# Causal mask of the self-attention row-maximum pass moved from a TensorE accumulation to a fused VectorE add-and-max

A Trainium2 kernel in raw Bass, reviewed for correctness before it was run.

## The reference

~~~python
import numpy as np
import jax
import jax.numpy as jnp
def _softmax(x, axis=-1):
    return jax.nn.softmax(x, axis=axis)
def _gelu(x):
    return jax.nn.gelu(x, approximate=True)
def _silu(x):
    return jax.nn.silu(x)
def _sigmoid(x):
    return jax.nn.sigmoid(x)
def _layernorm(x, axis=-1, eps=1e-05):
    m = jnp.mean(x, axis=axis, keepdims=True)
    v = jnp.var(x, axis=axis, keepdims=True)
    return (x - m) / jnp.sqrt(v + eps)
def _scatter_add(tgt, idx, src, axis=0):
    return tgt.at[idx].add(src)
def _segment_sum(src, seg, n):
    return jax.ops.segment_sum(src, seg, n)
kernel_name = 'mk_decoder_preln_d1_seqx_r4_24f6f0'
def setup_inputs(seed: int=0):
    np.random.seed(seed)
    _w = jnp.asarray
    def _rec_inputs():
        import jax
        import jax.numpy as jnp
        _rk = jax.random.key(seed)
        x = 7.22e-05 + 1 * jax.random.normal(jax.random.fold_in(_rk, 1), (2, 1024, 256), jnp.float32)
        _lenS = 1024 - jax.random.randint(jax.random.fold_in(_rk, 7), (2,), 0, max(1, 1024 // 4) + 1, jnp.int32)
        _lenS2 = 77 - jax.random.randint(jax.random.fold_in(_rk, 8), (2,), 0, max(1, 77 // 4) + 1, jnp.int32)
        _ctx_1024P = jax.random.normal(jax.random.fold_in(_rk, 11), (2, 16, 256), jnp.float32)
        _ctx_1024c = jax.random.dirichlet(jax.random.fold_in(_rk, 511), 0.3 * jnp.ones((16,), jnp.float32), (2, 77))
        _ctx_1024t = jnp.einsum('bsk,bkd->bsd', _ctx_1024c, _ctx_1024P)
        _ctx_1024t = _ctx_1024t * jax.lax.rsqrt(jnp.mean(jnp.square(_ctx_1024t)) + 1e-12) * 0.953939
        ctx_1024 = 4.13588e-05 + 0.999923 * (_ctx_1024t + 0.3 * jax.random.normal(jax.random.fold_in(_rk, 611), (2, 77, 256), jnp.float32))
        return (x, ctx_1024)
    x, ctx_1024 = _rec_inputs()
    def _L0_attn_setup():
        import jax, jax.numpy as jnp
        import numpy as np
        B, S, D, H = (2, 512, 256, 16)
        HD = D // H
        FF = 1024
        NUM_ITERS = 8
        DT = 0.1
        LN_EPS = 1e-05
        def _ln(x, g, b):
            m = jnp.mean(x, axis=-1, keepdims=True)
            v = jnp.var(x, axis=-1, keepdims=True)
            return (x - m) * jax.lax.rsqrt(v + LN_EPS) * g + b
        def _forward(x, qkv_w, qkv_b, out_w, out_b, g_attn, b_attn, g1, b1, g2, b2, w_ctx, w_x, b_inl, ff_w1, ff_b1, ff_w2, ff_b2):
            b, s, d = x.shape
            xn = _ln(x, g_attn, b_attn)
            qkv = (xn @ qkv_w + qkv_b).reshape(b, s, 3, H, HD)
            qkv = jnp.transpose(qkv, (2, 0, 3, 1, 4))
            q, k, v = (qkv[0], qkv[1], qkv[2])
            scores = jnp.einsum('bhqd,bhkd->bhqk', q, k) / np.sqrt(HD).astype(np.float32)
            causal = jnp.triu(jnp.ones((s, s), dtype=bool), 1)
            scores = jnp.where(causal[None, None], -jnp.inf, scores)
            attn_w = jax.nn.softmax(scores, axis=-1)
            attn = jnp.einsum('bhqk,bhkd->bhqd', attn_w, v)
            attn = jnp.transpose(attn, (0, 2, 1, 3)).reshape(b, s, d)
            attn = attn @ out_w + out_b
            x = x + attn
            ctx = attn.reshape(b * s, d)
            xs = _ln(x, g1, b1).reshape(b * s, d)
            vs = jnp.zeros_like(xs)
            def step(carry, _):
                xs, vs = carry
                u = jnp.tanh(ctx @ w_ctx + xs @ w_x + b_inl)
                vn = vs + DT * (u - xs - vs)
                xn_ = xs + DT * vn
                return ((xn_, vn), None)
            (xs, vs), _ = jax.lax.scan(step, (xs, vs), None, length=NUM_ITERS)
            x = x + xs.reshape(b, s, d)
            h = _ln(x, g2, b2)
            h = jax.nn.gelu(h @ ff_w1 + ff_b1, approximate=False)
            x = x + (h @ ff_w2 + ff_b2)
            return x
        key = jax.random.key(seed)
        ks = jax.random.split(key, 16)
        def xav(k, shape):
            lim = np.sqrt(6.0 / (shape[0] + shape[1]))
            return jax.random.uniform(k, shape, minval=-lim, maxval=lim, dtype=jnp.float32)
        return {'x': jax.random.normal(ks[0], (B, S, D), dtype=jnp.float32), 'qkv_w': xav(ks[1], (D, 3 * D)), 'qkv_b': jnp.zeros((3 * D,), jnp.float32), 'out_w': xav(ks[2], (D, D)), 'out_b': jnp.zeros((D,), jnp.float32), 'g_attn': jnp.ones((D,), jnp.float32), 'b_attn': jnp.zeros((D,), jnp.float32), 'g1': jnp.ones((D,), jnp.float32), 'b1': jnp.zeros((D,), jnp.float32), 'g2': jnp.ones((D,), jnp.float32), 'b2': jnp.zeros((D,), jnp.float32), 'w_ctx': xav(ks[3], (D, D)), 'w_x': xav(ks[4], (D, D)), 'b_inl': jnp.zeros((D,), jnp.float32), 'ff_w1': xav(ks[5], (D, FF)), 'ff_b1': jnp.zeros((FF,), jnp.float32), 'ff_w2': xav(ks[6], (FF, D)), 'ff_b2': jnp.zeros((D,), jnp.float32)}
    _L0_attn_all = _L0_attn_setup()
    _L0_attn_in = {k: v for k, v in _L0_attn_all.items() if k in ('qkv_w', 'qkv_b', 'out_w', 'out_b', 'g_attn', 'b_attn', 'g1', 'b1', 'g2', 'b2', 'w_ctx', 'w_x', 'b_inl', 'ff_w1', 'ff_b1', 'ff_w2', 'ff_b2')}
    del _L0_attn_all
    def _L0_xattn_setup():
        import jax, jax.numpy as jnp
        import numpy as np
        HEADS = 16
        D_MODEL = 256
        D_K = D_MODEL // HEADS
        key = jax.random.key(seed)
        ks = jax.random.split(key, 12)
        B, S = (4, 512)
        scale = 1.0 / np.sqrt(D_MODEL)
        inp = {'q': jax.random.normal(ks[0], (B, S, D_MODEL), jnp.float32), 'k': jax.random.normal(ks[1], (B, S, D_MODEL), jnp.float32), 'v': jax.random.normal(ks[2], (B, S, D_MODEL), jnp.float32), 'Wq': jax.random.normal(ks[3], (D_MODEL, D_MODEL), jnp.float32) * scale, 'bq': jnp.zeros((D_MODEL,), jnp.float32), 'Wk': jax.random.normal(ks[4], (D_MODEL, D_MODEL), jnp.float32) * scale, 'bk': jnp.zeros((D_MODEL,), jnp.float32), 'Wv': jax.random.normal(ks[5], (D_MODEL, D_MODEL), jnp.float32) * scale, 'bv': jnp.zeros((D_MODEL,), jnp.float32), 'Wo': jax.random.normal(ks[6], (D_MODEL, D_MODEL), jnp.float32) * scale, 'bo': jnp.zeros((D_MODEL,), jnp.float32)}
        return inp
    _L0_xattn_all = _L0_xattn_setup()
    _L0_xattn_in = {k: v for k, v in _L0_xattn_all.items() if k in ('Wq', 'bq', 'Wk', 'bk', 'Wv', 'bv', 'Wo', 'bo')}
    del _L0_xattn_all
    def _L0_ffn_setup():
        import jax, jax.numpy as jnp
        import numpy as np
        DIM = 256
        DEPTH = 7
        PAR = 8
        N_NODES = 2 ** (DEPTH + 1) - 1
        WIDTH = PAR * N_NODES
        key = jax.random.key(seed)
        k1, k2, k3, k4 = jax.random.split(key, 4)
        init_k = float(np.sqrt(1.0 / DIM))
        init_k2 = float(np.sqrt(1.0 / ((DEPTH + 1) * PAR)))
        oldx = jax.random.normal(k1, (4, 512, DIM), dtype=jnp.float32)
        W_in = jax.random.uniform(k2, (WIDTH, DIM), jnp.float32, -init_k, init_k)
        b_in = jax.random.uniform(k3, (WIDTH,), jnp.float32, -init_k, init_k)
        W_out = jax.random.uniform(k4, (DIM, WIDTH), jnp.float32, -init_k2, init_k2)
        return {'oldx': oldx, 'W_in': W_in, 'b_in': b_in, 'W_out': W_out}
    _L0_ffn_all = _L0_ffn_setup()
    _L0_ffn_in = {k: v for k, v in _L0_ffn_all.items() if k in ('W_in', 'b_in', 'W_out')}
    del _L0_ffn_all
    return {'x': x, 'ctx_1024': ctx_1024, 'L0_attn_qkv_w': _L0_attn_in['qkv_w'], 'L0_attn_qkv_b': _L0_attn_in['qkv_b'], 'L0_attn_out_w': _L0_attn_in['out_w'], 'L0_attn_out_b': _L0_attn_in['out_b'], 'L0_attn_g_attn': _L0_attn_in['g_attn'], 'L0_attn_b_attn': _L0_attn_in['b_attn'], 'L0_attn_g1': _L0_attn_in['g1'], 'L0_attn_b1': _L0_attn_in['b1'], 'L0_attn_g2': _L0_attn_in['g2'], 'L0_attn_b2': _L0_attn_in['b2'], 'L0_attn_w_ctx': _L0_attn_in['w_ctx'], 'L0_attn_w_x': _L0_attn_in['w_x'], 'L0_attn_b_inl': _L0_attn_in['b_inl'], 'L0_attn_ff_w1': _L0_attn_in['ff_w1'], 'L0_attn_ff_b1': _L0_attn_in['ff_b1'], 'L0_attn_ff_w2': _L0_attn_in['ff_w2'], 'L0_attn_ff_b2': _L0_attn_in['ff_b2'], 'L0_xattn_Wq': _L0_xattn_in['Wq'], 'L0_xattn_bq': _L0_xattn_in['bq'], 'L0_xattn_Wk': _L0_xattn_in['Wk'], 'L0_xattn_bk': _L0_xattn_in['bk'], 'L0_xattn_Wv': _L0_xattn_in['Wv'], 'L0_xattn_bv': _L0_xattn_in['bv'], 'L0_xattn_Wo': _L0_xattn_in['Wo'], 'L0_xattn_bo': _L0_xattn_in['bo'], 'L0_ffn_W_in': _L0_ffn_in['W_in'], 'L0_ffn_b_in': _L0_ffn_in['b_in'], 'L0_ffn_W_out': _L0_ffn_in['W_out']}
def reference(x, ctx_1024, L0_attn_qkv_w, L0_attn_qkv_b, L0_attn_out_w, L0_attn_out_b, L0_attn_g_attn, L0_attn_b_attn, L0_attn_g1, L0_attn_b1, L0_attn_g2, L0_attn_b2, L0_attn_w_ctx, L0_attn_w_x, L0_attn_b_inl, L0_attn_ff_w1, L0_attn_ff_b1, L0_attn_ff_w2, L0_attn_ff_b2, L0_xattn_Wq, L0_xattn_bq, L0_xattn_Wk, L0_xattn_bk, L0_xattn_Wv, L0_xattn_bv, L0_xattn_Wo, L0_xattn_bo, L0_ffn_W_in, L0_ffn_b_in, L0_ffn_W_out):
    import jax
    import jax.numpy as jnp
    def _L0_attn_ref(x, qkv_w, qkv_b, out_w, out_b, g_attn, b_attn, g1, b1, g2, b2, w_ctx, w_x, b_inl, ff_w1, ff_b1, ff_w2, ff_b2):
        import jax, jax.numpy as jnp
        import numpy as np
        B, S, D, H = (2, 512, 256, 16)
        HD = D // H
        FF = 1024
        NUM_ITERS = 8
        DT = 0.1
        LN_EPS = 1e-05
        def _ln(x, g, b):
            m = jnp.mean(x, axis=-1, keepdims=True)
            v = jnp.var(x, axis=-1, keepdims=True)
            return (x - m) * jax.lax.rsqrt(v + LN_EPS) * g + b
        def _forward(x, qkv_w, qkv_b, out_w, out_b, g_attn, b_attn, g1, b1, g2, b2, w_ctx, w_x, b_inl, ff_w1, ff_b1, ff_w2, ff_b2):
            b, s, d = x.shape
            xn = _ln(x, g_attn, b_attn)
            qkv = (xn @ qkv_w + qkv_b).reshape(b, s, 3, H, HD)
            qkv = jnp.transpose(qkv, (2, 0, 3, 1, 4))
            q, k, v = (qkv[0], qkv[1], qkv[2])
            scores = jnp.einsum('bhqd,bhkd->bhqk', q, k) / np.sqrt(HD).astype(np.float32)
            causal = jnp.triu(jnp.ones((s, s), dtype=bool), 1)
            scores = jnp.where(causal[None, None], -jnp.inf, scores)
            attn_w = jax.nn.softmax(scores, axis=-1)
            attn = jnp.einsum('bhqk,bhkd->bhqd', attn_w, v)
            attn = jnp.transpose(attn, (0, 2, 1, 3)).reshape(b, s, d)
            attn = attn @ out_w + out_b
            x = x + attn
            ctx = attn.reshape(b * s, d)
            xs = _ln(x, g1, b1).reshape(b * s, d)
            vs = jnp.zeros_like(xs)
            def step(carry, _):
                xs, vs = carry
                u = jnp.tanh(ctx @ w_ctx + xs @ w_x + b_inl)
                vn = vs + DT * (u - xs - vs)
                xn_ = xs + DT * vn
                return ((xn_, vn), None)
            (xs, vs), _ = jax.lax.scan(step, (xs, vs), None, length=NUM_ITERS)
            x = x + xs.reshape(b, s, d)
            h = _ln(x, g2, b2)
            h = jax.nn.gelu(h @ ff_w1 + ff_b1, approximate=False)
            x = x + (h @ ff_w2 + ff_b2)
            return x
        return _forward(x, qkv_w, qkv_b, out_w, out_b, g_attn, b_attn, g1, b1, g2, b2, w_ctx, w_x, b_inl, ff_w1, ff_b1, ff_w2, ff_b2)
    def _L0_xattn_ref(q, k, v, Wq, bq, Wk, bk, Wv, bv, Wo, bo):
        import jax, jax.numpy as jnp
        import numpy as np
        HEADS = 16
        D_MODEL = 256
        D_K = D_MODEL // HEADS
        B, S, _ = q.shape
        def proj(x, W, b):
            return (x @ W.T + b).reshape(B, -1, HEADS, D_K).transpose(0, 2, 1, 3)
        qh = proj(q, Wq, bq)
        kh = proj(k, Wk, bk)
        vh = proj(v, Wv, bv)
        scores = jnp.einsum('bhsd,bhtd->bhst', qh, kh) / jnp.sqrt(jnp.float32(D_K))
        attn = jax.nn.softmax(scores, axis=-1)
        ctx = jnp.einsum('bhst,bhtd->bhsd', attn, vh)
        concat = ctx.transpose(0, 2, 1, 3).reshape(B, S, D_MODEL)
        return concat @ Wo.T + bo
    def _L0_ffn_ref(oldx, W_in, b_in, W_out):
        import jax, jax.numpy as jnp
        import numpy as np
        DIM = 256
        DEPTH = 7
        PAR = 8
        N_NODES = 2 ** (DEPTH + 1) - 1
        WIDTH = PAR * N_NODES
        x = oldx.reshape(-1, DIM)
        B = x.shape[0]
        logits = x @ W_in.T + b_in
        decisions = (logits > 0).astype(jnp.int32).reshape(B, PAR, N_NODES)
        acts = jax.nn.silu(logits).reshape(B, PAR, N_NODES)
        current = jnp.zeros((B, PAR), dtype=jnp.int32)
        dmap = jax.nn.one_hot(current, N_NODES, dtype=acts.dtype)
        for d in range(DEPTH):
            cur_platform = 2 ** d - 1
            next_platform = 2 ** (d + 1) - 1
            moves = jnp.take_along_axis(decisions, current[..., None], axis=2)[..., 0]
            current = (current - cur_platform) * 2 + moves + next_platform
            dmap = dmap + jax.nn.one_hot(current, N_NODES, dtype=acts.dtype)
        masked = acts * jax.lax.stop_gradient(dmap)
        out = masked.reshape(B, WIDTH) @ W_out.T
        return out.reshape(oldx.shape)
    x = x + _L0_attn_ref(_layernorm(x, axis=-1), L0_attn_qkv_w, L0_attn_qkv_b, L0_attn_out_w, L0_attn_out_b, L0_attn_g_attn, L0_attn_b_attn, L0_attn_g1, L0_attn_b1, L0_attn_g2, L0_attn_b2, L0_attn_w_ctx, L0_attn_w_x, L0_attn_b_inl, L0_attn_ff_w1, L0_attn_ff_b1, L0_attn_ff_w2, L0_attn_ff_b2)
    x = x + _L0_xattn_ref(_layernorm(x, axis=-1), ctx_1024, ctx_1024, L0_xattn_Wq, L0_xattn_bq, L0_xattn_Wk, L0_xattn_bk, L0_xattn_Wv, L0_xattn_bv, L0_xattn_Wo, L0_xattn_bo)
    x = x + _L0_ffn_ref(_layernorm(x, axis=-1), L0_ffn_W_in, L0_ffn_b_in, L0_ffn_W_out)
    return x
_drawn_inputs = setup_inputs
def setup_inputs(seed=0):
    import zlib
    import numpy as np
    out = dict(_drawn_inputs(seed))
    spreads = {'L0_attn_qkv_b': (0.0, 0.1),
     'L0_attn_out_b': (0.0, 0.1),
     'L0_attn_g_attn': (1.0, 0.6),
     'L0_attn_b_attn': (0.0, 0.1),
     'L0_attn_g1': (1.0, 0.2),
     'L0_attn_b1': (0.0, 0.1),
     'L0_attn_g2': (1.0, 0.2),
     'L0_attn_b2': (0.0, 0.341),
     'L0_attn_b_inl': (0.0, 0.8),
     'L0_attn_ff_b1': (0.0, 0.1),
     'L0_attn_ff_b2': (0.0, 0.1),
     'L0_xattn_bq': (0.0, 0.543),
     'L0_xattn_bk': (0.0, 0.8),
     'L0_xattn_bv': (0.0, 0.1),
     'L0_xattn_bo': (0.0, 0.1)}
    factors = {'L0_attn_w_ctx': 3.586, 'L0_ffn_b_in': 2.777}
    for name, (base, spread) in spreads.items():
        noise = np.random.default_rng([zlib.crc32(name.encode()), seed]).standard_normal(out[name].shape)
        drawn = base * np.exp(spread * noise) if base else spread * noise
        out[name] = jnp.asarray(drawn.astype(out[name].dtype))
    for name, factor in factors.items():
        out[name] = (out[name] * factor).astype(out[name].dtype)
    return out
~~~

## The kernel before

This version passed the check below.

Parts that the change does not touch are left out, as marked.

~~~python
from contextlib import ExitStack
import concourse.bass as bass
from concourse import mybir
F32 = mybir.dt.float32
F32R = mybir.dt.float32r
BF16 = mybir.dt.bfloat16
ALU = mybir.AluOpType
ACT = mybir.ActivationFunctionType
AX_X = mybir.AxisListType.X
P = 128
BATCH, SEQ, D = 2, 1024, 256
TOK = BATCH * SEQ
KT = D // P
CH = 512
NCH = TOK // CH
TPC = CH // P
HEADS, HD = 16, 16
CTX = 77
CTXP = 78
FF = 1024
FT = FF // P
NITER, DT = 8, 0.1
WPIECE = (KT * FF + FT * D) // NITER
TREES, DEPTH = 8, 7
NODES = 2 ** (DEPTH + 1) - 1
INNER = 2 ** DEPTH - 1
LEAVES = NODES - INNER
WT = 2 * P * KT + 2 * D
XQUADS = BATCH * KT * 2
XROWS = 3 * 2 * HD
CK = BATCH * CTXP
EPS = 1e-5
SCALE = HD ** -0.5
LEAD = 8
LOW = -1e30
VEC = {}
for _name, _n in [("bqk", 4), ("g_attn", 2), ("b_attn", 2), ("bo", 2), ("g1", 2), ("b1", 2), ("binl", 2),
                  ("g2", 2), ("b2", 2), ("ffb1", FT), ("ffb2", 2), ("xbq", 2), ("xbk", 2), ("xbo", 2),
                  ("eps", 1), ("hmask", P // HD), ("jmask", 2)]:
    VEC[_name] = (sum(n for _, n in VEC.values()), _n)
NVEC = sum(n for _, n in VEC.values())
HT = P // HD
QUADS = HT // 4
ITS = KT * BATCH
def layer(nc, a, out_t):
    r3 = nc.dram_tensor("r3", (ITS, HT, SEQ), F32).ap()
    xr3 = nc.dram_tensor("xr3", (BATCH * KT, HT, SEQ), F32).ap()
    ctx = ExitStack()
    with ctx:
        def sb(name, shape, dt=F32, stack=ctx):
            return stack.enter_context(nc.sbuf_tensor(name, shape, dt))
        def with_low(name, shape, stack=ctx):
            with ExitStack() as low_stack:
                low = sb(f"{name}_lo", shape, F32, low_stack)
            return sb(name, shape, F32, stack), low
        def sem(name):
            return ctx.enter_context(nc.semaphore(name))
        psum = ctx.enter_context(nc.psum_tensor("psum", [P, 8, CH], F32))
        pflat = psum[:].rearrange("p b n -> p (b n)")
        def bank(i, n=CH):
            return psum[:, i, 0:n]
        def tok(t, k, c):
            return t[:, k, bass.ds(c * CH, CH)]
        vec = sb("vec", [P, NVEC])
        mean_w = sb("mean_w", [P, P])
        ident = sb("ident", [P, P])
        ident_b = sb("ident_b", [P, P], BF16)
        caus_f = sb("caus_f", [P, P])
        causal_b = sb("causal_b", [P, P], BF16)
        vbias = sb("vbias", [P, D])
        same_head = caus_f
        b1_scaled = sb("b1_scaled", [P, KT])
        own_part = sb("own_part", [P, HD])
        res = sb("res", [P, KT, TOK])
        nrm, nrm_lo = with_low("nrm", [P, KT, TOK])
        stage = sb("stage", [P, QUADS, SEQ])
        sd = sb("sd", [P, 2, 2, TPC])
        rs = sb("rs", [P, 2, 2, TPC])
        wide = sb("wide", [P, KT, TOK])
        part_max = sb("part_max", [P, 32, SEQ // P])
        row_max = sb("row_max", [P, 32])
        neg_max = sb("neg_max", [32, 2, P], F32R)
        xrow_max = sb("xrow_max", [P, 2, 32])
        s_w3 = ExitStack()
        w3 = sb("w3", [P, KT, 3 * D], F32, s_w3)
        def v_(name, i=0, rows=P):
            at = VEC[name][0] + i
            return vec[0:rows, at:at + 1]
        values = wide[:].rearrange("p k t -> p (k t)").rearrange("p (i t f) -> p i t f", i=ITS, f=P)
        den = wide[:].rearrange("p k t -> p (k t)").rearrange("p (i n) -> p i n", i=ITS)
        scratch = wide
        s_self = ExitStack()
        sums = sb("sums", [P, ITS, SEQ // HD], F32, s_self)
        recip = sb("recip", [P, ITS, SEQ // HD], F32, s_self)
        prob = sb("prob", [P, 2, 2, 2, CH], F32, s_self)
        q2 = sb("q2", [P, 2, 2, SEQ], F32R, s_self)
        nat_hi = sb("nat_hi", [P, 4, SEQ], F32, s_self)
        nat_lo = sb("nat_lo", [P, 4, SEQ], F32, s_self)
        k1 = sb("k1", [P, 2, 4, SEQ], F32R, s_self)
        k2 = sb("k2", [P, 2, 2, 2, SEQ], F32R, s_self)
        vq = sb("vq", [P, 2, SEQ // P, 4, 32], F32, s_self)
        s_self.close()
        s_w3.close()
        s_decide = ExitStack()
        decide = sb("decide", [P, 2, CH], BF16, s_decide)
        s_decide.close()
        kbd = sb("kbd", [P, P // HD, KT * CK], F32R)
        wx4 = sb("wx4", [P, KT, 4 * D])
        sel = sb("sel", [P, 2 * P], BF16)
        xk2 = sb("xk2", [P, 2, KT, 4, CK], F32R)
# ... lines 111 to 230 left out
        SSTEPS, DIAGS = len(self_steps), sum(st[3] for st in self_steps)
        self_units = [(kt, i) for i in range(SEQ // P) for kt in range(i + 1)]
        SUNITS = len(self_units)
# ... lines 234 to 246 left out
        QK_TILES = [(c, t) for c in range(2) for t in (2, 0, 3, 1)] \
# ... lines 248 to 277 left out
        def cols_of(c):
            return slice(c * CH, (c + 1) * CH)
        def rounded(t):
            return t.bitcast(F32R)
        def three(pe, out, w_hi, w_lo, x_hi, x_lo, start, stop):
# ... lines 283 to 295 left out
        STEPS = TREES * NCH
# ... lines 297 to 301 left out
        UNITS = 2 * NCH
# ... lines 303 to 353 left out
        def _(sp):
# ... lines 355 to 359 left out
            def load_k1(n, done, at):
# ... lines 361 to 363 left out
                for h in range(4):
                    rows = slice(64 * qd + HD * h, 64 * qd + HD * h + HD)
                    sp.dma_start(k1[rows, qd, h, at].bitcast(F32), nat_hi[rows, 2 + m, at]).then_inc(done, 16)
            def load_q2k2(n):
                b, m, qd = place(n)
                if n >= 2:
                    sp.wait_ge(st_ps, 2 * SSTEPS * (n - 1))
                for r in range(3):
                    for p in range(2):
                        rows = slice(64 * qd + 32 * p, 64 * qd + 32 * p + 32)
                        sp.dma_start(q2[32 * r:32 * r + 32, qd, p, :].bitcast(F32),
                                     (nat_lo if r == 2 else nat_hi)[rows, m, :]).then_inc(q2k2_in[qd], 16)
                        for j in range(2):
                            rows = slice(64 * qd + 32 * p + HD * j, 64 * qd + 32 * p + HD * j + HD)
                            sp.dma_start(k2[32 * r + HD * j:32 * r + HD * j + HD, qd, p, j, :].bitcast(F32),
                                         (nat_lo if r == 1 else nat_hi)[rows, 2 + m, :]).then_inc(q2k2_in[qd], 16)
            def load_neg_max(n):
                b, m, qd = place(n)
# ... lines 382 to 400 left out
            for j in range(2):
                sp.dma_start(k2[XROWS + j:XROWS + j + 1, :, :, 1 - j, :].rearrange("r a p n -> r (a p) n").bitcast(F32),
                             k1[0:1, 1, :, :].bitcast(F32)).then_inc(keys_one, 16)
            sp.wait_ge(qk_hi, qk_at(0, 2) + 1)
            load_k1(0, k1_first, slice(0, CH))
# ... lines 406 to 479 left out
                        sp.wait_ge(xst_ps, 4 * n)
                    load_q(n + 2, slice(0, SEQ))
                if n >= 1:
                    pack_values(n - 1)
                if n == 5:
                    sp.wait_ge(xq2_in[0], q_loaded(3))
                    load_tree(0)
                if n == 6:
                    load_tree(1)
                if n == 7:
                    sp.wait_ge(xq2_in[1], q_loaded(7))
                    load_tree(2)
            pack_values(XQUADS - 1)
            load_tree(3)
            sp.wait_ge(xpv_ps, 2 * XQUADS)
            for t in (4, 5):
                load_tree(t)
            sp.wait_ge(xo_ps, 2 * KT)
            for t in (6, 7):
                load_tree(t)
            for c in range(NCH - 1):
                sp.wait_ge(tree_out, c + 2)
                sp.dma_start(out_t[:, :, c * CH:(c + 1) * CH], res[:, :, c * CH:(c + 1) * CH]).then_inc(out_st, 16)
            for m in range(KT):
                sp.wait_ge(tree_out, NCH + m + 1)
                sp.dma_start(out_t[:, m, cols_of(NCH - 1)], res[:, m, cols_of(NCH - 1)]).then_inc(out_st, 16)
            sp.wait_ge(out_st, 16 * (NCH + 1))
        @block.gpsimd
        def _(pool):
            pool.memset(part_max[:], -3e38)
            pool.memset(k1[:].bitcast(F32), 0.0).then_inc(zeros_set, 1)
            pool.memset(k2[:].bitcast(F32), 0.0).then_inc(zeros_set, 1)
            pool.wait_ge(zeros_set, 2)
            pool.memset(k2[XROWS:XROWS + 2].bitcast(F32), 1.0).then_inc(ones_set, 1)
            pool.wait_ge(ones_set, 1)
            pool.wait_ge(c_in, 16 * 4)
            pool.tensor_copy(ident_b[:], ident[:])
            pool.tensor_copy(causal_b[:], caus_f[:])
            pool.memset(vq[:], 1.0).then_inc(zeros_set, 1)
            pool.wait_ge(zeros_set, 3)
            pool.memset(q2[XROWS:P].bitcast(F32), 0.0).then_inc(zeros_set, 1)
            pool.wait_ge(zeros_set, 4)
            pool.sem_inc(consts, 1)
            def qk_low(c, t):
                pool.wait_ge(qk_raw, qk_at(c, t) + 1)
                at = slice(c % 2 * CH, (c % 2 + 1) * CH)
                pool.tensor_tensor(nat_lo[:, t, at].bitcast(F32R), nat_lo[:, t, at], nat_hi[:, t, at], ALU.subtract)\
                    .then_inc(qk_lo, 1)
            def copy_values(n):
                b, m, qd = place(n)
                if n >= 2:
                    pool.wait_ge(pv_ps, 2 * (n - 1))
                at = slice(m * P + 64 * qd, m * P + 64 * qd + 64)
                pool.tensor_tensor(vq[:, qd, :, :, 0:HD],
                                   values[:, 2 * b + m, :, 64 * qd:64 * qd + 64].rearrange("p t (h d) -> p t h d", h=4),
                                   vbias[:, at].rearrange("p (o h d) -> p o h d", o=1, h=4)
                                   .to_broadcast([P, SEQ // P, 4, HD]), ALU.add).then_inc(vq_ready, 1)
            for c, t in QK_TILES[:8]:
                qk_low(c, t)
            pool.wait_ge(w_in3, 32)
            pool.wait_ge(v_done, 8)
            copy_values(0)
            for n in range(XQUADS):
                for s, (c, kt, q0, diag, first, last) in enumerate(self_steps):
                    if diag:
                        for p in range(2):
                            pool.wait_ge(prob_ready, 2 * (n * SSTEPS + s) + p + 1)
                            blk = prob[:, s % 2, p, :, q0:q0 + P]
                            pool.affine_select(out=blk, in_=blk, compare_op=ALU.is_ge, fill=0.0, base=0,
                                               pattern=[[0, 2], [1, P]], channel_multiplier=-1)\
                                .then_inc(prob_masked, 1)
                    if s == 4 and n + 1 < XQUADS:
                        copy_values(n + 1)
                    if qk_tile_of(n, s):
# ... lines 554 to 563 left out
            def split_weights(i):
                pool.wait_ge(wt_in[i % 2], 16 * (i // 2) + 16)
                pool.tensor_copy(rounded(hi_of(i)), raw_of(i)).then_inc(wt_h, 1)
                pool.wait_ge(wt_h, i + 1)
                pool.tensor_tensor(rounded(lo_of(i)), raw_of(i), hi_of(i), ALU.subtract).then_inc(wt_l, 1)
            pool.wait_ge(x0_in, 16)
            for c in range(NCH):
                pool.wait_ge(ln3.d_ready, 2 * (ln3.at + c) + 2)
                for m in range(KT):
                    pool.tensor_tensor(res[:, m, cols_of(c)], res[:, m, cols_of(c)], x0[:, m, cols_of(c)], ALU.add)\
                        .then_inc(x0_added, 1)
            pool.wait_ge(xk_hi_s, KT)
            pool.wait_ge(c_ps, UNITS)
            for h in range(P // HD):
                ins = pool.tensor_scalar(kbd[:, h, :].rearrange("p (k n) -> p k n", k=KT), xk_hi, v_("hmask", h),
                                         None, ALU.mult)
            ins.then_inc(zeros_set, 1)
            pool.wait_ge(xk_in, 16 * 12)
            pool.wait_ge(zeros_set, 7)
            for j in range(2):
                ins = pool.tensor_scalar(xk2[0:XROWS + 2, j].rearrange("p m s n -> p (m s) n"),
                                         xk_raw[0:XROWS + 2].rearrange("p m s n -> p (m s) n"),
                                         v_("jmask", j, XROWS + 2), None, ALU.mult)
            ins.then_inc(xkeys, 1)
            pool.wait_ge(xkeys, 2)
            def spread_cross(i):
# ... lines 590 to 593 left out
                pool.dma_start(quot_b[b][:, 1, m, :],
                               xr3[i].rearrange("h (u n) -> h u n", u=1).to_broadcast([HT, HD, SEQ]))\
                    .then_inc(xden_in, 16)
            split_weights(0)
# ... lines 598 to 605 left out
        def _(act):
            for t, n in ((vec[:], "vec"), (ident[:], "ident"), (caus_f[:], "causal"), (mean_w[:], "mean_w")):
                act.dma_start(t, a[n]).then_inc(c_in, 16)
            act.dma_start(vbias[:], a["vbias"]).then_inc(w_in3, 16)
# ... lines 610 to 731 left out
            for n in range(NITER):
# ... lines 733 to 742 left out
                for i in pieces_in(n):
                    act.activation(rounded(wff_hi[:, piece(i)]), wff[:, piece(i)], ACT.Copy).then_inc(wff_h, 1)
            def third_high(c):
                for k in range(KT):
# ... lines 747 to 766 left out
            for c in range(NCH):
                norm, nc = norm_beside(c)
                for m in range(FT + 1):
# ... lines 770 to 774 left out
                    if m > 0:
                        act.wait_ge(gelu, FT * c + m + 4)
                        act.activation(rounded(hid_hi[:, m - 1, :]), hid[:, m - 1, :], ACT.Copy).then_inc(hid_h, 1)
                    if m == 4 and c == 0:
                        third_high(1)
# ... lines 780 to 832 left out
            def tree_high(c):
                act.wait_ge(ln5.out, 2 * c + 2)
                if c >= 2:
                    act.wait_ge(lg_ps, TREES * (c - 1))
                act.activation(rounded(tree_hi[:, c % 2]), nrm[:, :, cols_of(c)], ACT.Copy).then_inc(ln5.hi, 1)
            tree_high(0)
            tree_high(1)
# ... lines 840 to 848 left out
            def high_part(st):
                act.wait_ge(msk_ready, st.g + 1)
                if st.g >= 2:
                    act.wait_ge(out_ps, st.g - 1)
                act.activation(rounded(masked_hi[:, st.buf]), masked[:, st.buf], ACT.Copy).then_inc(msk_h, 1)
            def last_norm(g):
                if g == 6:
# ... lines 856 to 868 left out
        def _(dve):
            def total(L):
                def chunk(c):
                    dve.wait_ge(*((x_in[c], 16) if L.ready is None else (L.ready, L.per * (c + 1) + L.plus)))
                    if L.at + c >= 2:
                        dve.wait_ge(L.mean, L.at + c - 1)
                    dve.tensor_tensor(L.sum_of(0, c), L.src[:, 0, cols_of(c)], L.src[:, 1, cols_of(c)], ALU.add)\
                        .then_inc(L.total, 1)
                return chunk
# ... lines 878 to 884 left out
            def total_squares(L):
                def chunk(c):
                    dve.wait_ge(L.sq, L.at + c + 1)
                    if L.at + c >= 2:
                        dve.wait_ge(L.var, L.at + c - 1)
                    dve.tensor_tensor(L.sum_of(1, c), L.square(c)[:, 0], L.square(c)[:, 1], ALU.add).then_inc(L.sqs, 1)
                return chunk
            def invert(L):
# ... lines 893 to 904 left out
                            dve.scalar_tensor_tensor(at, at, v_(L.gain, k), r, ALU.mult, ALU.mult).then_inc(L.scaled, 1)
                        else:
                            dve.tensor_tensor(at, at, r, ALU.mult).then_inc(L.out, 1)
                return chunk
            dve.wait_ge(c_in, 64)
            dve.tensor_scalar(b1_scaled[:], vec[:, VEC["b1"][0]:VEC["b1"][0] + KT], 1 / (DT * DT), None, ALU.mult)\
                .then_inc(b1_set, 1)
            dve.tensor_reduce(own_part[:], ident[:].rearrange("p (h s) -> p s h", s=HD), AX_X, ALU.add)\
                .then_inc(part_set, 1)
            def invert_first(c):
                r, r2 = rs[:, c % 2, 0, :], rs[:, c % 2, 1, :]
                dve.wait_ge(ln1.sd, c + 1)
                if c >= 2:
                    dve.wait_ge(ln1.bc, c - 1)
                dve.reciprocal(r, sd[:, c % 2, 0, :]).then_inc(xl_ready, 1)
                dve.wait_ge(xl_ready, c + 1)
                dve.tensor_tensor(r2, r, r, ALU.mult).then_inc(r1sq, 1)
                dve.wait_ge(r1sq, c + 1)
                dve.tensor_tensor(sd[:, c % 2, 1, :], r2, bank(ln1.bank(c), TPC), ALU.mult).then_inc(v2, 1)
            def invert_second(c):
                dve.wait_ge(sd2, c + 1)
                dve.reciprocal(rs[:, c % 2, 1, :], sd[:, c % 2, 1, :]).then_inc(ln1.rs, 1)
            def scale_twice(c):
                dve.wait_ge(ln1.bc, c + 1)
                for k in range(KT):
                    at = res[:, k, cols_of(c)]
                    dve.tensor_tensor(at, at, bank(ln1.bank(c)), ALU.mult).then_inc(rs2, 1)
                dve.wait_ge(rs2, 2 * c + 2)
                for k in range(KT):
                    dve.scalar_tensor_tensor(nrm[:, k, cols_of(c)], res[:, k, cols_of(c)], v_("g_attn", k), bank(4),
                                             ALU.mult, ALU.mult).then_inc(ln1.scaled, 1)
            def maximum(n, u):
                kt, i = self_units[u]
                dve.wait_ge(mx_ps, n * SUNITS + u + 1)
                if u == 0 and n >= 1:
                    dve.wait_ge(mx_row, n)
                dve.tensor_reduce(part_max[:].rearrange("q (j p i) k -> q p j i k", j=2, p=2)[:, :, :, i, kt],
                                  bank(5 + unit_slot[n, u] % 3).rearrange("q (p j k) -> q p j k", p=2, j=2),
                                  AX_X, ALU.max).then_inc(mx_free, 1)
            def gather(n):
                dve.wait_ge(mx_free, (n + 1) * SUNITS)
                if n >= 1:
                    dve.wait_ge(mx_turned, n)
                dve.tensor_reduce(row_max[:], part_max[:], AX_X, ALU.max).then_inc(mx_row, 1)
            def negate(n):
                dve.wait_ge(mx_turned, n + 1)
                if n >= 2:
                    dve.wait_ge(neg_in[n % 2], 16 * (n // 2))
                dve.tensor_scalar(neg_max[:, n % 2, :], bank(5 + turn_slot[n] % 3, P)[0:32], -1.0, None, ALU.mult)\
                    .then_inc(mx_neg, 1)
            def invert_sums(i):
                for qd in range(2):
                    dve.wait_ge(sum_in[qd], 16 * (i + 1))
                dve.reciprocal(recip[:, i, :], sums[:, i, :]).then_inc(rec, 1)
            def normalize(c):
                b, at = c // 2, slice(c % 2 * CH, (c % 2 + 1) * CH)
                dve.wait_ge(den_in[b], 16 * KT)
                for qd in range(2):
                    dve.wait_ge(num_in[b][qd], 16 * 4 * KT)
                num = nrm[:, :, cols_of(c)]
                dve.tensor_tensor(num, num, den[:, KT * b:KT * b + KT, at], ALU.mult).then_inc(attn_ready, 1)
            total(ln1)(0)
            center(ln1)(0)
            total(ln1)(1)
            total_squares(ln1)(0)
            center(ln1)(1)
            invert_first(0)
            total_squares(ln1)(1)
            invert_second(0)
            invert_first(1)
            total(ln1)(2)
            scale_twice(0)
            invert_second(1)
# ... lines 978 to 1019 left out
            def add_attention(c):
                dve.wait_ge(ctx_ready, 2 * c + 2)
                at = cols_of(c)
                dve.tensor_tensor(res[:, :, at], attn_o[:, :, at], res[:, :, at], ALU.add).then_inc(res1, 1)
            skewed((normalize_late, 0), (scale(ln2), 5), (invert(ln2), 4), (total_squares(ln2), 3), (center(ln2), 2),
                   (add_attention, 1), (total(ln2), 1))
            def add_state(c):
                for m in range(KT):
                    dve.wait_ge(y_ready, UNITS * NITER + 2 * c + m + 1)
                    at = res[:, m, cols_of(c)]
                    dve.scalar_tensor_tensor(at, nrm[:, m, cols_of(c)], DT * DT, at, ALU.mult, ALU.add).then_inc(res2, 1)
            def third_low(c):
                for k in range(KT):
                    dve.wait_ge(ln3.hi, 2 * c + k + 1)
                    dve.scalar_tensor_tensor(rounded(nrm_lo[:, k, cols_of(c)]), nrm[:, k, cols_of(c)], v_("b2", k),
                                             nrm_hi[:, c, k, :], ALU.add, ALU.subtract).then_inc(ln3.out, 1)
            def advance(n, u):
                now, nxt = state(n)[:, u % 2, unit_at(u)], state(n + 1)[:, u % 2, unit_at(u)]
                dve.wait_ge(u_ready, UNITS * n + u + 1)
                if n == 0:
                    dve.scalar_tensor_tensor(nxt, now, 1 - DT * DT, nxt, ALU.mult, ALU.add).then_inc(y_ready, 1)
                else:
                    dve.wait_ge(lag_ready, UNITS * (n - 1) + u + 1)
                    dve.scalar_tensor_tensor(nxt, lag[:, u % 2, unit_at(u)], DT - 1, nxt, ALU.mult, ALU.add)\
                        .then_inc(y_ready, 1)
            def look_back(n, u):
                dve.wait_ge(y_ready, UNITS * (n + 1) + u + 1)
                dve.scalar_tensor_tensor(lag[:, u % 2, unit_at(u)], state(n + 1)[:, u % 2, unit_at(u)],
                                         -(2 - DT - DT * DT) / (1 - DT), state(n)[:, u % 2, unit_at(u)],
                                         ALU.mult, ALU.add).then_inc(lag_ready, 1)
            def split_low(i):
                dve.wait_ge(wff_h, i + 1)
                dve.tensor_tensor(rounded(wff_lo[:, piece(i)]), wff[:, piece(i)], wff_hi[:, piece(i)], ALU.subtract)\
                    .then_inc(wff_l, 1)
            def context_values():
                dve.wait_ge(xk_hi_s, KT)
                for m in range(KT):
                    dve.scalar_tensor_tensor(xk_lo[:, m, :].bitcast(F32R), context_bank(m), v_("xbk", m),
                                             xk_hi[:, m, :], ALU.add, ALU.subtract).then_inc(xk_free, 1)
                for b in range(BATCH):
                    dve.wait_ge(xv_ps, b + 1)
                    dve.wait_ge(zeros_set, 5)
                    dve.tensor_tensor(xvq[0:CTX, b, :, 0:HD], bank(6 + b, D)[0:CTX].rearrange("p (h d) -> p h d", d=HD),
                                      xvbias[0:CTX, :].rearrange("p (h d) -> p h d", d=HD), ALU.add).then_inc(xv_done, 1)
            for n in range(NITER - 1):
                for c in range(NCH):
# ... lines 1066 to 1090 left out
            def xq_low(c, m):
                dve.wait_ge(xq_hi_s, 2 * c + m + 1)
                dve.scalar_tensor_tensor(rounded(xq_part(c, m, 1)), bank(xq_bank(c)), v_("xbq", m),
                                         xq_part(c, m, 0), ALU.add, ALU.subtract).then_inc(xq_free, 1)
            def cross_max(n, i):
                at = slot_of(n, i)
                dve.wait_ge(xmx_ps, at + 1)
                dve.tensor_reduce(xrow_max[:, n % 2, :].rearrange("q (j p i) -> q p j i", j=2, p=2)[:, :, :, i],
                                  bank(slot_bank(at), 4 * CTXP).rearrange("q (p j k) -> q p j k", p=2, j=2),
                                  AX_X, ALU.max).then_inc(xmx_free, 1)
            def cross_neg(n):
                at = slot_of(n, 8)
# ... lines 1103 to 1107 left out
            for c in range(NCH):
# ... lines 1109 to 1152 left out
                for m in range(KT):
                    at = res[:, m, cols_of(c)]
                    dve.scalar_tensor_tensor(at, bank(4 + m), v_("ffb2", m), at, ALU.add, ALU.add).then_inc(res4, 1)
            def add_cross(c, m):
                dve.wait_ge(xo_ps, 2 * c + m + 1)
                at = res[:, m, cols_of(c)]
                dve.scalar_tensor_tensor(at, bank(xo_bank(c, m)), v_("xbo", m), at, ALU.add, ALU.add).then_inc(res5, 1)
            def invert_cross(i):
                b, m = i // KT, i % KT
# ... lines 1162 to 1171 left out
            def join_heads():
                dve.wait_ge(consts, 1)
                dve.tensor_copy(same_head[:].rearrange("p (h u) -> p h u", u=HD),
                                vec[:, VEC["hmask"][0]:VEC["hmask"][0] + HT].rearrange("p (h u) -> p h u", u=1)
                                .to_broadcast([P, HT, HD])).then_inc(part_set, 1)
            def normalize_part(j):
                c, m = part(j)
# ... lines 1179 to 1254 left out
            def decisions(st):
# ... lines 1256 to 1258 left out
                dve.tensor_scalar(decide[:, st.buf, :], bank(logit_bank(st.g, 0)), wt_bias[:, st.tree, 0:1], 0.0,
                                  ALU.add, ALU.is_gt).then_inc(dec_ready, 1)
            def mask(st):
                dve.wait_ge(cnt_ps, st.g + 1)
                dve.wait_ge(silu_ready, 2 * st.g + 2)
                if st.g >= 2:
                    dve.wait_ge(out_ps, st.g - 1)
                dve.scalar_tensor_tensor(masked[:, st.buf], psum[:, 4:6, :], 0.0, silu[:, st.buf],
                                         ALU.is_equal, ALU.mult).then_inc(msk_ready, 1)
                dve.wait_ge(msk_h, st.g + 1)
                dve.tensor_tensor(rounded(masked_lo[:, st.buf]), masked[:, st.buf], masked_hi[:, st.buf], ALU.subtract)\
                    .then_inc(msk_l, 1)
            def add_out(st):
                if st.tree < TREES - 1:
                    return
                if st.g < STEPS - 1:
                    dve.wait_ge(out_ps, st.g + 1)
                    dve.tensor_tensor(res[:, :, st.at], psum[:, 6:8, :], res[:, :, st.at], ALU.add).then_inc(tree_out, 1)
                    return
                for m in range(KT):
                    dve.wait_ge(out_ps, STEPS + m)
                    dve.tensor_tensor(res[:, m, st.at], bank(6 + m), res[:, m, st.at], ALU.add).then_inc(tree_out, 1)
            def last_norm(g):
                if g == 2:
# ... lines 1283 to 1315 left out
        def _(pe):
            pe.wait_ge(c_in, 64)
            def mean(L):
                def chunk(c):
                    pe.wait_ge(L.total, L.at + c + 1)
                    pe.matmul(bank(L.bank(c)), mean_w[:], L.sum_of(0, c), start=True, stop=True).then_inc(L.mean, 1)
                return chunk
            def variance(L):
                def chunk(c):
                    pe.wait_ge(L.sqs, L.at + c + 1)
                    for t in range(TPC):
                        mm = pe.matmul(bank(L.bank(c))[:, t:t + 1], L.sum_of(1, c)[:, t * P:(t + 1) * P],
                                       mean_w[:, 0:1], start=True, stop=True)
                    mm.then_inc(L.var, 1)
                return chunk
            def spread_out(L):
                def chunk(c):
# ... lines 1333 to 1335 left out
                    for i in range(2 if L is ln1 else 1):
                        for t in range(TPC):
                            mm = pe.matmul(bank((L.bank(c), 4)[i])[:, t * P:(t + 1) * P],
                                           rs[:, c % 2, i, t:t + 1].to_broadcast([P, P]), ident[:],
                                           start=True, stop=True)
                    mm.then_inc(L.bc, 1)
                return chunk
# ... lines 1343 to 1345 left out
                if c < 2:
                    if qk_at(c, t) > 4:
                        pe.wait_ge(qk_raw, qk_at(c, t) - 1)
                else:
                    pe.wait_ge(*slot_free(qk_slot[c, t]))
                for k in range(KT):
                    mm = pe.matmul(qk_bank(c, t), w3[:, k, t * P:(t + 1) * P], nrm[:, k, cols_of(c)],
                                   start=k == 0, stop=k == 1)
                mm.then_inc(qk_ps, 1)
            def values_of(u):
                pe.wait_ge(ln1.out, 2 * NCH)
                if u >= 2:
                    pe.wait_ge(v_done, u - 1)
                for t in range(2):
                    for k in range(KT):
                        at = (2 * u + t) * P
                        mm = pe.matmul(bank(2 + u % 2)[:, t * D:(t + 1) * D], nrm[:, k, at:at + P],
                                       w3[:, k, 2 * D:3 * D], start=k == 0, stop=k == 1)
                mm.then_inc(v_ps, 1)
            def unit(n, u):
                b, m, qd = place(n)
                kt, i = self_units[u]
                at = unit_slot[n, u]
                pe.wait_ge(qk_hi, qk_at(2 * b + i // TPC, m) + 1)
                if n == 0 and u == 0:
                    pe.wait_ge(consts, 1)
                    pe.wait_ge(k1_first, 16 * 4)
                elif n == 0 and i == kt == TPC:
                    pe.wait_ge(k1_in[0], 16 * 4)
                elif u == 0:
                    pe.wait_ge(k1_in[qd], 16 * 4 * (n // 2 + 1))
                if at >= 3:
                    pe.wait_ge(*slot_free(at))
                else:
                    pe.wait_ge(qk_raw, at + 1)
                heads = bank(5 + at % 3).rearrange("q (h k) -> q h k", h=4)
                mm = pe.matmul(heads, rounded(nat_hi[:, m, i * P:(i + 1) * P]), k1[:, qd, :, kt * P:(kt + 1) * P],
                               start=True, stop=i != kt)
                if i == kt:
                    mm = pe.matmul(heads, ident_b[:],
                                   causal_b[:].rearrange("q (h k) -> q h k", h=1).to_broadcast([P, 4, P]),
                                   start=False, stop=True)
                mm.then_inc(mx_ps, 1)
            def turn(n):
                pe.wait_ge(mx_row, n + 1)
                pe.wait_ge(*slot_free(turn_slot[n]))
                pe.transpose(bank(5 + turn_slot[n] % 3, P)[0:32], row_max[:], ident[:]).then_inc(mx_turned, 1)
            def scores(n, s, p):
                b, m, qd = place(n)
                c, kt, q0, diag, first, last = self_steps[s]
                g = n * SSTEPS + s
                if g > 0:
                    pe.wait_ge(prob_ready, 2 * g + p - 1)
                for j in range(2):
                    mm = pe.matmul(bank(2 * p + j)[:, q0:CH], k2[:, qd, p, j, kt * P:(kt + 1) * P],
                                   q2[:, qd, p, c * CH + q0:(c + 1) * CH], start=True, stop=True)
                mm.then_inc(st_ps, 1)
            def weigh(n, s):
                b, m, qd = place(n)
                c, kt, q0, diag, first, last = self_steps[s]
                g = n * SSTEPS + s
                if s == 0:
                    pe.wait_ge(vq_ready, n + 1)
                if first:
                    pe.wait_ge(o_done, 2 * n + c)
                if diag:
                    pe.wait_ge(prob_masked, 2 * (n * DIAGS + sum(st[3] for st in self_steps[:s + 1])))
                pe.wait_ge(prob_ready, 2 * g + 2)
                for h in range(4):
                    mm = pe.matmul(psum[32 * h:32 * h + 32, 4, q0:CH], vq[:, qd, kt, h, :],
                                   prob[:, s % 2, h // 2, h % 2, q0:CH], start=first, stop=last)
                if last:
                    mm.then_inc(pv_ps, 1)
            def ahead(n, s, quarter):
                for at, u in share(n, s, quarter):
                    unit(at, u)
                if turns_after(n, s, quarter):
                    turn(n + 1)
            mean(ln1)(0)
# ... lines 1425 to 1510 left out
            def cross_unit(n, i):
# ... lines 1512 to 1520 left out
                pe.matmul(bank(slot_bank(at), 4 * CTXP).rearrange("q (h k) -> q h k", h=4),
                          rounded(xq_b[b][:, 0, m, i * P:(i + 1) * P]),
                          kbd[:, 4 * qd:4 * qd + 4, m * CK + b * CTXP:m * CK + (b + 1) * CTXP],
                          start=True, stop=True).then_inc(xmx_ps, 1)
            def cross_turn(n):
                at = slot_of(n, 8)
                pe.wait_ge(xmx_free, max(at - 1, slot_of(n, 7) + 1))
                pe.transpose(bank(slot_bank(at), P)[0:32], xrow_max[:, n % 2, :], ident[:]).then_inc(xmx_ps, 1)
            def cross_scores(g, p):
                n, s = g // 2, g % 2
# ... lines 1531 to 1549 left out
            def denominators(j):
# ... lines 1551 to 1557 left out
                pe.matmul(bank(7), same_head[:], quot_b[0][:, 1, m, cols_of(c)],
                          start=True, stop=True).then_inc(xden_ps, 1)
            def cross_project(c, m):
                pe.wait_ge(xattn_ready, (4, 4, 5, 6)[c])
# ... lines 1562 to 1780 left out
INS = ["xT", "vec", "ident", "causal", "mean_w", "wqkv", "vbias", "wo", "wctx", "wx", "wff", "wx4", "wt", "wtb",
       "sel", "ctxT", "xvbias"]
def kernel(**inp):
# ... lines 1784 to 1791 left out
    A, X, T = "L0_attn_", "L0_xattn_", "L0_ffn_"
# ... lines 1793 to 1822 left out
    arrays = {
# ... lines 1824 to 1829 left out
        "vbias": np.tile(qkv_b[None, 2 * D:], (P, 1)),
# ... lines 1831 to 1834 left out
        "sel": sel, "ctxT": tiles(context.T), "xvbias": np.tile(f[X + "bv"][None], (P, 1)),
# ... lines 1836 to 1838 left out
    for n in INS:
        arr = np.ascontiguousarray(arrays[n])
        feed[f"in_{n}"] = arr
        aps[n] = nc.dram_tensor(f"in_{n}", arr.shape, mybir.dt.from_np(arr.dtype), kind="ExternalInput").ap()
    out = nc.dram_tensor("out_t", (P, KT, TOK), F32, kind="ExternalOutput").ap()
# ... lines 1844 to 1847 left out
~~~

## The change

The row-maximum pass used a second bf16 matmul, identity times causal mask, to add the mask to every diagonal score block in PSUM. The new version drops that matmul and its two bf16 constants. VectorE now adds `caus_f` to each head's 128×128 diagonal block and takes the row maximum in one `tensor_tensor_reduce`, whose accumulator lands directly in `part_max`. This takes work off TensorE and removes two set-up copies from the Pool queue; off-diagonal units keep the single `tensor_reduce`.

~~~diff
--- before.py
+++ after.py
@@ -63,15 +63,14 @@
             return t[:, k, bass.ds(c * CH, CH)]
         vec = sb("vec", [P, NVEC])
         mean_w = sb("mean_w", [P, P])
         ident = sb("ident", [P, P])
-        ident_b = sb("ident_b", [P, P], BF16)
         caus_f = sb("caus_f", [P, P])
-        causal_b = sb("causal_b", [P, P], BF16)
         vbias = sb("vbias", [P, D])
         same_head = caus_f
         b1_scaled = sb("b1_scaled", [P, KT])
         own_part = sb("own_part", [P, HD])
+        ordered = sb("ordered", [P, P])
         res = sb("res", [P, KT, TOK])
         nrm, nrm_lo = with_low("nrm", [P, KT, TOK])
         stage = sb("stage", [P, QUADS, SEQ])
         sd = sb("sd", [P, 2, 2, TPC])
@@ -512,10 +511,8 @@
             pool.wait_ge(zeros_set, 2)
             pool.memset(k2[XROWS:XROWS + 2].bitcast(F32), 1.0).then_inc(ones_set, 1)
             pool.wait_ge(ones_set, 1)
             pool.wait_ge(c_in, 16 * 4)
-            pool.tensor_copy(ident_b[:], ident[:])
-            pool.tensor_copy(causal_b[:], caus_f[:])
             pool.memset(vq[:], 1.0).then_inc(zeros_set, 1)
             pool.wait_ge(zeros_set, 3)
             pool.memset(q2[XROWS:P].bitcast(F32), 0.0).then_inc(zeros_set, 1)
             pool.wait_ge(zeros_set, 4)
@@ -937,8 +934,17 @@
                 kt, i = self_units[u]
                 dve.wait_ge(mx_ps, n * SUNITS + u + 1)
                 if u == 0 and n >= 1:
                     dve.wait_ge(mx_row, n)
+                if i == kt:
+                    for p in range(2):
+                        for j in range(2):
+                            at = (2 * p + j) * P
+                            ins = dve.tensor_tensor_reduce(
+                                ordered[:], psum[:, 5 + unit_slot[n, u] % 3, at:at + P], caus_f[:], 1.0, -3e38,
+                                ALU.add, ALU.max, accum_out=part_max[:, 16 * j + 8 * p + i, kt:kt + 1])
+                    ins.then_inc(mx_free, 1)
+                    return
                 dve.tensor_reduce(part_max[:].rearrange("q (j p i) k -> q p j i k", j=2, p=2)[:, :, :, i, kt],
                                   bank(5 + unit_slot[n, u] % 3).rearrange("q (p j k) -> q p j k", p=2, j=2),
                                   AX_X, ALU.max).then_inc(mx_free, 1)
             def gather(n):
@@ -1378,15 +1384,10 @@
                     pe.wait_ge(*slot_free(at))
                 else:
                     pe.wait_ge(qk_raw, at + 1)
                 heads = bank(5 + at % 3).rearrange("q (h k) -> q h k", h=4)
-                mm = pe.matmul(heads, rounded(nat_hi[:, m, i * P:(i + 1) * P]), k1[:, qd, :, kt * P:(kt + 1) * P],
-                               start=True, stop=i != kt)
-                if i == kt:
-                    mm = pe.matmul(heads, ident_b[:],
-                                   causal_b[:].rearrange("q (h k) -> q h k", h=1).to_broadcast([P, 4, P]),
-                                   start=False, stop=True)
-                mm.then_inc(mx_ps, 1)
+                pe.matmul(heads, rounded(nat_hi[:, m, i * P:(i + 1) * P]), k1[:, qd, :, kt * P:(kt + 1) * P],
+                          start=True, stop=True).then_inc(mx_ps, 1)
             def turn(n):
                 pe.wait_ge(mx_row, n + 1)
                 pe.wait_ge(*slot_free(turn_slot[n]))
                 pe.transpose(bank(5 + turn_slot[n] % 3, P)[0:32], row_max[:], ident[:]).then_inc(mx_turned, 1)
~~~

## The check

The check is the build for the chip, then a run in the instruction-level simulator with its race detector on. The run must end, and the outputs must be finite and agree with the reference within bounds. The ways it can end:

A. it passes
B. a data race: two accesses to the same memory (SBUF, PSUM or DRAM) that nothing orders, a PSUM bank conflict among them
C. a semaphore race: a wait that different increments can meet, or an increment or clear that is not ordered with a wait and can change what the wait sees
D. deadlock or hang: instructions wait on each other for ever, whether the build finds the cycle, the simulator stops, or the run times out
E. NaN or inf turns up in an output or on the way
F. wrong values: finite, but they differ from the reference by more than the check allows
G. a read of memory that was never written or still holds another tile's data, or an access out of bounds
H. the build refuses the kernel: no space, an operand or instruction that the hardware rules do not allow, or a check of the builder such as low-precision accumulation
I. the chip stops the program with an error

## The review, before the run

**`ordered`, the new scratch tile (least trusted).** Each diagonal unit issues four `dve.tensor_tensor_reduce(ordered[:], ...)` in a row.
- All four write the same `[P, P]` bytes. None of the first three increments a semaphore, and VectorE waits on nothing between them.
- With 8 diagonal units per quad and 8 quads, that is 256 writes to one buffer.
- Between units, the wait is `dve.wait_ge(mx_ps, ...)`. That is TensorE progress and need not imply that the previous diagonal's last write has finished.
- Nobody reads `ordered`, so values cannot suffer. A detector that wants same-engine accesses ordered by a semaphore would still see write against write.

The surrounding code behaves as if such ordering is required.
- `maximum` waits `mx_row, n` before overwriting `part_max`, which only VectorE's own `gather` read. That is a same-engine write-after-read.
- Pool waits `zeros_set, 2` between `memset(k2[:])` and `memset(k2[XROWS:XROWS + 2])`, a same-engine write-after-write.
- No visible scratch is rewritten by one engine back to back without a wait. Four separate outputs with a wait on reuse, or a wait per write, would close this.

**`part_max`.** The view "q (j p i) k" gives index 16j + 8p + i, and the new `part_max[:, 16 * j + 8 * p + i, kt:kt + 1]` matches. The four columns of a unit are disjoint. Pool's -3e38 fill precedes through `consts` → `unit` → `mx_ps`. `gather` waits for all 36 units, `(n + 1) * SUNITS`. Safe.

**PSUM slots.** The bank is laid out "q (p j k)", and `at = (2 * p + j) * P` matches. `ins.then_inc(mx_free, 1)` sits on the last of four in-order reads, so the count remains one per unit and `slot_free` is unchanged. Pool's `kbd` loop also signals only on its last instruction. Safe.

**`mx_ps`.** Still one increment per unit, now on a matmul with `start=True, stop=True`. There is no leftover open accumulation group. Safe.

**`caus_f`.** It is loaded under `c_in`, and VectorE starts with `dve.wait_ge(c_in, 64)`. It aliases `same_head`, which `join_heads` overwrites waiting only on `consts`. `join_heads` is defined, and so called, after the self-attention part of the VectorE program. The last `gather` has by then waited for all `mx_free` increments, which covers the new reads. Safe.

**Orientation and numerics.** Identity times mask added `causal[q, k]` at partition q, and the new add uses the same partition and column. The diagonal key is always allowed, so each row keeps a finite maximum. -1e30 plus a score does not overflow, and the -3e38 seed is neutral for max. The stabilising maximum should be unchanged.

**Space.** Two bf16 `[P, P]` tiles (256 bytes each per partition) leave and one fp32 tile (512 bytes) arrives, all before `res`. Later offsets do not move.

**Legality.** There is one PSUM input, one SBUF input and an SBUF output, all fp32 and all starting at partition 0. The Trainium skill's PSUM page allows at most one PSUM tensor input for a VectorE instruction, so this fits. Whether the builder and back end accept `tensor_tensor_reduce` with `ALU.add`, `ALU.max` and these positional scalars cannot be settled from the visible code; some risk remains.

**Pool start-up.** Removing two unsignalled copies leaves `zeros_set` and `consts` counts unchanged. `ident_b` and `causal_b` have no remaining visible reader. No new wait creates a cycle.

The open suspicion is the unordered rewriting of `ordered`. The Trainium skill's VectorE page says the pipeline drain does not make same-engine read-after-write safe. It does not say that about write-after-write, so a pass is possible if the detector treats in-order writes of one engine as ordered.

Chances: A 0.29, B 0.55, C 0.01, D 0.01, E 0.01, F 0.03, G 0.01, H 0.08, I 0.01.

Forecast: B.

## The result

The version failed with a data race.

~~~text
RaceCondition: Single-core race (core 0)
WRITE(ordered) without proper synchronization with prior op WRITE(ordered) which is DVE instruction #37, but this WRITE is only synchronized with DVE instructions through #33.
Prior Instruction I-2622 : DVE TENSOR_TENSOR_REDUCE_ADD_MAX wait:S[mx_ps]>=1 out=[dt.float32@ordered_set:[[128, 128], [1, 128]], dt.float32@part_max_set:[[256, 128], [1, 1]]] in=[dt.float32@psum_set+2560:[[4096, 128], [1, 128]], dt.float32@caus_f_set:[[128, 128], [1, 128]], -300000000000000000000000000000000000000, 1] isa_opcode=174 verify=True op_name=TENSOR_TENSOR_REDUCE_ADD_MAX rd1_en=True subdim=0 shape=CustomDveShape.TTSS imm2=0.0 row=1 perf_max=0 stateful=False 
Current Instruction I-2623 : DVE TENSOR_TENSOR_REDUCE_ADD_MAX out=[dt.float32@ordered_set:[[128, 128], [1, 128]], dt.float32@part_max_set+128:[[256, 128], [1, 1]]] in=[dt.float32@psum_set+2688:[[4096, 128], [1, 128]], dt.float32@caus_f_set:[[128, 128], [1, 128]], -300000000000000000000000000000000000000, 1] isa_opcode=174 verify=True op_name=TENSOR_TENSOR_REDUCE_ADD_MAX rd1_en=True subdim=0 shape=CustomDveShape.TTSS imm2=0.0 row=1 perf_max=0 stateful=False 
~~~

## The repair

A later version passed the same check. Against the failing version:

~~~diff
--- before.py
+++ after.py
@@ -63,19 +63,18 @@
             return t[:, k, bass.ds(c * CH, CH)]
         vec = sb("vec", [P, NVEC])
         mean_w = sb("mean_w", [P, P])
         ident = sb("ident", [P, P])
         caus_f = sb("caus_f", [P, P])
         vbias = sb("vbias", [P, D])
         same_head = caus_f
         b1_scaled = sb("b1_scaled", [P, KT])
         own_part = sb("own_part", [P, HD])
-        ordered = sb("ordered", [P, P])
         res = sb("res", [P, KT, TOK])
         nrm, nrm_lo = with_low("nrm", [P, KT, TOK])
         stage = sb("stage", [P, QUADS, SEQ])
         sd = sb("sd", [P, 2, 2, TPC])
         rs = sb("rs", [P, 2, 2, TPC])
         wide = sb("wide", [P, KT, TOK])
         part_max = sb("part_max", [P, 32, SEQ // P])
         row_max = sb("row_max", [P, 32])
         neg_max = sb("neg_max", [32, 2, P], F32R)
@@ -934,19 +933,20 @@
                 kt, i = self_units[u]
                 dve.wait_ge(mx_ps, n * SUNITS + u + 1)
                 if u == 0 and n >= 1:
                     dve.wait_ge(mx_row, n)
                 if i == kt:
                     for p in range(2):
                         for j in range(2):
                             at = (2 * p + j) * P
                             ins = dve.tensor_tensor_reduce(
-                                ordered[:], psum[:, 5 + unit_slot[n, u] % 3, at:at + P], caus_f[:], 1.0, -3e38,
+                                psum[:, 5 + unit_slot[n, u] % 3, at:at + P],
+                                psum[:, 5 + unit_slot[n, u] % 3, at:at + P], caus_f[:], 1.0, -3e38,
                                 ALU.add, ALU.max, accum_out=part_max[:, 16 * j + 8 * p + i, kt:kt + 1])
                     ins.then_inc(mx_free, 1)
                     return
                 dve.tensor_reduce(part_max[:].rearrange("q (j p i) k -> q p j i k", j=2, p=2)[:, :, :, i, kt],
                                   bank(5 + unit_slot[n, u] % 3).rearrange("q (p j k) -> q p j k", p=2, j=2),
                                   AX_X, ALU.max).then_inc(mx_free, 1)
             def gather(n):
                 dve.wait_ge(mx_free, (n + 1) * SUNITS)
                 if n >= 1:
~~~

## Which parts matter

Each of these was run through the same check:

- only the part of the repair at lines 943 to 943 (from `ordered[:], psum[:, 5 + unit_slot[n, u] % 3, at:at + P], caus_f[:], 1.`) of the failing version: passed the check

## Why

**The fault.** The four trips of the `p`, `j` loop in `maximum` all pass the same output:

`ordered[:], psum[:, 5 + unit_slot[n, u] % 3, at:at + P], caus_f[:], 1.0, -3e38,`

Only the accumulator column and the PSUM columns change from trip to trip. The only signal, `ins.then_inc(mx_free, 1)`, comes after the loop. VectorE executes no wait between the four instructions, so each rewrites all of `ordered` with no semaphore ordering it after the previous write.

**Reading the message.** The prior instruction carries `wait:S[mx_ps]>=1`. With `n * SUNITS + u + 1` equal to 1, that is n = 0, u = 0, and the first entry of `self_units` is (0, 0), a diagonal.

- Its PSUM operand starts at 2560 = 5 × 512, which is bank 5 with `at` = 0. It therefore belongs to p = 0, j = 0.
- The current instruction has no wait. It reads from 2688 = 2560 + 128 and accumulates into `part_max_set+128`.
- Row 16·j + 8·p + i of `part_max` starts at 8 times that number, so 128 is row 16, which means p = 0, j = 1.

The very first pair of calls therefore fails. The first write is VectorE instruction #37, while the second is ordered only after instructions through #33. Issue order on VectorE did not count as synchronisation for this detector.

The two accumulator outputs, at offsets 0 and 128, are disjoint columns. The message names only `ordered`.

**What the repair does.** The output becomes the same PSUM slice as the first input, `psum[:, 5 + unit_slot[n, u] % 3, at:at + P]`. `at` takes the values 0, 128, 256 and 384, so the four outputs of a unit are disjoint. Each overwrites only the scores that its own instruction consumes.

Across units, the bank already has a handshake. VectorE signals `mx_free`. TensorE waits `slot_free(at)` before a later unit's matmul into the bank, and VectorE waits for that matmul's `mx_ps`. The body of `slot_free` is left out, but the passing run supports the chain. This is a cure: VectorE rewrites no slice of the bank without a semaphore path between.

The in-place form loses nothing visible. Each diagonal score is needed only for the maximum, and the next unit's matmul on the bank uses `start=True`.

**Which lines matter.** The change at line 943 alone passed the check. Removing `ordered = sb("ordered", [P, P])` is tidying. Moving the mask off TensorE and dropping `ident_b` and `causal_b` stay in the passing version, so they are not at fault.

**What is not settled.** The run stopped at the first pair. Whether two diagonal units would also have raced on `ordered` across the `mx_ps` wait is not shown. Four separate scratch tiles, or a semaphore wait after each call, were not run. What VectorE instructions #34 to #36 are cannot be read from the message.

## On a chip

Probably only the checker objects. Nothing visible reads `ordered`, and the repaired kernel builds without the tile, so the order in which the four writes land cannot change a value. This rests on the code; the skill's VectorE page reports stale same-engine reads after writes but gives no measurement of write against write.

## The review in hindsight

The review put this place first and forecast the right letter. The deciding step was "None of the first three increments a semaphore, and VectorE waits on nothing between them", backed by Pool's wait on `zeros_set, 2` between its two memsets of `k2` as a sign that same-engine write-after-write is guarded in this kernel. The tool named exactly that pair, in the first diagonal unit.

Its side suspicion, that the `mx_ps` wait may not cover the previous diagonal's last write, was neither confirmed nor refuted, because the run stopped earlier. The doubts about legality and about the rest of the change are closed by the repaired version, which keeps the same instruction and passes.

## What to carry to other kernels

When a fused reduce must write an elementwise result that nobody wants, treat that throwaway output as a real buffer. In this check, two back-to-back VectorE writes to it with no wait between them were a race even though nothing reads it. Check which location each call writes and which semaphore orders every reuse of that location. If the output goes over an input, check also that nothing else needs that input and that the engine may write that memory in that dtype. When one instruction is split into several, compare the outputs of the pieces with each other, because a semaphore on the last piece orders nothing among them.
